# A change to a kernel

A Trainium2 kernel in Tile. Each change is traced through the code before it is run; then its result is given, and at the end why.

## The inputs

From the reference program:

~~~python
kernel_name = 'mk_conv_attn_hybrid_d2_conv_nchw384_d136e6'
~~~

The reference program's inputs, by name, type and shape:

~~~text
x: float32 [4, 384, 32, 32]
L0_conv_x_proj_weight: float32 [4, 44, 384]
L0_conv_dt_projs_weight: float32 [4, 384, 12]
L0_conv_dt_projs_bias: float32 [4, 384]
L0_conv_A_logs: float32 [1536, 16]
L0_conv_Ds: float32 [1536]
L0_conv_ln_weight: float32 [384]
L0_conv_ln_bias: float32 [384]
L1_attn_Wq: float32 [384, 384]
L1_attn_Wk: float32 [384, 384]
L1_attn_Wv: float32 [384, 384]
L1_ffn_gate_w: float32 [384, 4]
L1_ffn_gate_b: float32 [4]
L1_ffn_w1: float32 [4, 384, 1536]
L1_ffn_b1: float32 [4, 1536]
L1_ffn_w2: float32 [4, 1536, 384]
L1_ffn_b2: float32 [4, 384]
~~~

## The kernel

This version passes the check below.

~~~python
from contextlib import ExitStack
import concourse.bass as bass
import concourse.tile as tile
from concourse import mybir
from concourse.masks import make_identity
from concourse._compat import with_exitstack
F32 = mybir.dt.float32
AF = mybir.ActivationFunctionType
ALU = mybir.AluOpType
AX = mybir.AxisListType
PSUM = bass.MemoryType.PSUM
DRAM = bass.MemoryType.DRAM
P = 128
B = 4
C = 384
M = C // P
HW = 32
L = HW * HW
NH = L // 512
K = 4
N = 16
R = 12
E = 4
HID = 4 * C
NF = HID // P
BC0 = 32
XD = BC0 + 2 * N
NEG = -1.0e30
DJ = 32
NI = P // DJ
NQ = N // NI
NJ = P // DJ
NG = C // DJ
PAIRS = ((0, 2), (1, 3))
@with_exitstack
def hybrid_kernel(
    ctx: ExitStack,
    tc: tile.TileContext,
    x: bass.AP,
    w_x: bass.AP,
    w_dt: bass.AP,
    dt_bias: bass.AP,
    a_logs: bass.AP,
    d_skip: bass.AP,
    ln_w: bass.AP,
    ln_b: bass.AP,
    wq: bass.AP,
    wk: bass.AP,
    wv: bass.AP,
    gate_w: bass.AP,
    gate_b: bass.AP,
    w1: bass.AP,
    b1: bass.AP,
    w2: bass.AP,
    b2: bass.AP,
    group: bass.AP,
    out: bass.AP,
):
    nc = tc.nc
    const = ctx.enter_context(tc.tile_pool(name="const", bufs=1))
    dram = ctx.enter_context(tc.tile_pool(name="dram", bufs=1, space=DRAM))
    ident = const.tile([P, P], F32, tag="ident", name="ident")
    make_identity(nc, ident)
    mean_w = const.tile([P, P], F32, tag="mean_w", name="mean_w")
    nc.vector.memset(mean_w, 1.0 / C)
    eps = const.tile([P, 1], F32, tag="eps", name="eps")
    nc.vector.memset(eps, 1e-5)
    x1 = [dram.tile([P, M, L], F32, tag=f"x1_{b}", name=f"x1_{b}") for b in range(B)]
    def layernorm(psum, tmp, dst, src, name):
        mu = psum.tile([P, 512], F32, tag="pm", name=f"mu_{name}")
        for c in range(M):
            nc.tensor.matmul(mu, mean_w, src[:, c, :], start=(c == 0), stop=(c == M - 1))
        nc.vector.tensor_tensor(
            dst, src, mu.unsqueeze(1).to_broadcast([P, M, 512]), ALU.subtract
        )
        sq = tmp.tile([P, M, 512], F32, tag="ln_sq", name=f"sq_{name}")
        nc.scalar.activation(sq, dst, AF.Square)
        var = psum.tile([P, 512], F32, tag="pm", name=f"var_{name}")
        for c in range(M):
            nc.tensor.matmul(var, mean_w, sq[:, c, :], start=(c == 0), stop=(c == M - 1))
        rstd = tmp.tile([P, 512], F32, tag="ln_rstd", name=f"rstd_{name}")
        nc.scalar.activation(rstd, var, AF.Sqrt, bias=eps)
        nc.vector.reciprocal(rstd, rstd)
        nc.vector.tensor_tensor(
            dst, dst, rstd.unsqueeze(1).to_broadcast([P, M, 512]), ALU.mult
        )
    with ExitStack() as ph:
        wts = ph.enter_context(tc.tile_pool(name="s_w", bufs=1))
        one = ph.enter_context(tc.tile_pool(name="s_one", bufs=1))
        two = ph.enter_context(tc.tile_pool(name="s_two", bufs=2))
        bcp = ph.enter_context(tc.tile_pool(name="s_bc", bufs=3))
        dtp = ph.enter_context(tc.tile_pool(name="s_dt", bufs=6))
        hp = ph.enter_context(tc.tile_pool(name="s_h", bufs=4))
        scr = ph.enter_context(tc.tile_pool(name="s_scr", bufs=4, space=DRAM))
        ps_y = ph.enter_context(tc.tile_pool(name="s_psy", bufs=1, space=PSUM))
        ps_b = ph.enter_context(tc.tile_pool(name="s_psb", bufs=2, space=PSUM))
        ps_m = ph.enter_context(tc.tile_pool(name="s_psm", bufs=2, space=PSUM))
        def load_x(b):
            xn = one.tile([P, M, L], F32, tag="xn", name=f"xn_{b}")
            nc.sync.dma_start(xn, x[b].rearrange("(m p) l -> p m l", p=P))
            return xn
        first_x = load_x(0)
        grp = wts.tile([P, M, C], F32, tag="grp", name="grp")
        nc.scalar.dma_start(grp, group.rearrange("(c p) d -> p c d", p=P))
        wx = wts.tile([P, M, K, XD], F32, tag="wx", name="wx")
        nc.scalar.dma_start(wx, w_x.rearrange("(c p) k j -> p c k j", p=P))
        wdt = wts.tile([R, K, C], F32, tag="wdt", name="wdt")
        nc.scalar.dma_start(wdt, w_dt)
        dtb = wts.tile([P, K, M], F32, tag="dtb", name="dtb")
        nc.scalar.dma_start(dtb, dt_bias)
        lnw = wts.tile([P, M], F32, tag="lnw", name="lnw")
        nc.scalar.dma_start(lnw, ln_w)
        lnb = wts.tile([P, M], F32, tag="lnb", name="lnb")
        nc.scalar.dma_start(lnb, ln_b)
        dsk = wts.tile([P, M, K], F32, tag="dsk", name="dsk")
        nc.scalar.dma_start(dsk, d_skip)
        dsum = wts.tile([P, M], F32, tag="dsum", name="dsum")
        nc.vector.tensor_reduce(dsum, dsk, AX.X, ALU.add)
        a_raw = wts.tile([P, K * NG, N], F32, tag="a_raw", name="a_raw")
        for i in range(NI):
            nc.scalar.dma_start(
                a_raw[i * DJ : (i + 1) * DJ], a_logs.rearrange("(g d) n -> d g n", d=DJ)
            )
        a4 = wts.tile([P, K * NG, NQ], F32, tag="a4", name="a4")
        for i in range(NI):
            s = slice(i * DJ, (i + 1) * DJ)
            nc.vector.tensor_copy(
                a4[s], a_raw[s].rearrange("p g (q i) -> p g q i", i=NI)[:, :, :, i]
            )
        nc.scalar.activation(a4, a4, AF.Exp)
        nc.vector.tensor_scalar_mul(a4, a4, -1.0)
        sel = wts.tile([P, DJ], F32, tag="sel", name="sel")
        nc.vector.tensor_reduce(sel, ident.rearrange("p (i d) -> p d i", d=DJ), AX.X, ALU.add)
        def groupnorm(b, xn):
            st = two.tile([P, M, NH, 6], F32, tag="gn_st", name=f"gn_st_{b}")
            mv = two.tile([P, M, 2], F32, tag="gn_mv", name=f"gn_mv_{b}")
            for m in range(M):
                for h in range(NH):
                    nc.vector.bn_stats(st[:, m, h, :], xn[:, m, h * 512 : (h + 1) * 512])
                nc.vector.bn_aggr(mv[:, m, :], st[:, m].rearrange("p h s -> p (h s)"))
            def over_group(v, name):
                ps = ps_m.tile([P, 512], F32, tag="pm", name=f"gn_{name}_{b}")
                for m in range(M):
                    for c in range(M):
                        nc.tensor.matmul(
                            ps[:, m : m + 1],
                            grp[:, c, m * P : (m + 1) * P],
                            v[:, c : c + 1],
                            start=(c == 0),
                            stop=(c == M - 1),
                        )
                return ps[:, :M]
            mean_c = two.tile([P, M], F32, tag="gn_mc", name=f"gn_mc_{b}")
            nc.vector.tensor_copy(mean_c, mv[:, :, 0])
            mean = two.tile([P, M], F32, tag="gn_mean", name=f"gn_mean_{b}")
            nc.vector.tensor_copy(mean, over_group(mean_c, "mean"))
            dev = two.tile([P, M], F32, tag="gn_dev", name=f"gn_dev_{b}")
            nc.vector.tensor_sub(dev, mean_c, mean)
            nc.vector.tensor_mul(dev, dev, dev)
            nc.vector.tensor_add(dev, dev, mv[:, :, 1])
            rstd = two.tile([P, M], F32, tag="gn_rstd", name=f"gn_rstd_{b}")
            nc.scalar.activation(rstd, over_group(dev, "var"), AF.Sqrt, bias=eps)
            nc.vector.reciprocal(rstd, rstd)
            xt = one.tile([P, M, L], F32, tag="xt", name=f"xt_{b}")
            for m in range(M):
                nc.vector.tensor_scalar(
                    xn[:, m, :], xn[:, m, :], mean[:, m : m + 1], rstd[:, m : m + 1],
                    ALU.subtract, ALU.mult,
                )
                nc.scalar.copy(
                    xt[:, m, :].rearrange("p (w h) -> p w h", h=HW),
                    xn[:, m, :].rearrange("p (h w) -> p w h", w=HW),
                )
            return xt
        pend = {}
        def project_x(b, k):
            u = state[b][0] if k % 2 == 0 else state[b][1]
            xd = two.tile([XD, L], F32, tag=f"xd{k // 2}", name=f"xd_{b}_{k}")
            for h in range(NH):
                s = bass.ts(h, 512)
                ps = ps_m.tile([P, 512], F32, tag="pm", name=f"pxd_{b}_{k}_{h}")
                for c in range(M):
                    nc.tensor.matmul(
                        ps[:XD, :], wx[:, c, k, :], u[:, c, s], start=(c == 0), stop=(c == M - 1)
                    )
                nc.scalar.copy(xd[:, s], ps[:XD, :])
            rows = scr.tile([2, N, L], F32, tag="rows", name=f"rows_{b}_{k}")
            nc.sync.dma_start(rows.rearrange("j n l -> (j n) l"), xd[BC0:XD, :])
            dts = scr.tile([2, C, L], F32, tag="dts", name=f"dts_{b}_{k}")
            pend[b, k] = (u, xd, rows, dts)
        def project_dt(b, k, m):
            u, xd, rows, dts = pend[b, k]
            dt = two.tile([P, 2, L], F32, tag="dt", name=f"dt_{b}_{k}_{m}")
            for h in range(NH):
                s = bass.ts(h, 512)
                ps = ps_m.tile([P, 512], F32, tag="pm", name=f"pdt_{b}_{k}_{m}_{h}")
                nc.tensor.matmul(
                    ps, wdt[:, k, m * P : (m + 1) * P], xd[:R, s], start=True, stop=True
                )
                (nc.scalar.activation(dt[:, 0, s], ps, AF.Exp, bias=dtb[:, k, m : m + 1]), nc.scalar.activation(dt[:, 0, s], dt[:, 0, s], AF.Ln, bias=1.0))
            nc.vector.tensor_mul(dt[:, 1, :], dt[:, 0, :], u[:, m, :])
            nc.scalar.dma_start(
                dts[:, m * P : (m + 1) * P, :].rearrange("j p l -> p j l"), dt
            )
        def spread_dt(b, k, g):
            dts = pend[b, k][3]
            out_ = []
            for j, tag in enumerate(("dt4", "du4")):
                t = dtp.tile([P, L], F32, tag=tag, name=f"{tag}_{b}_{k}_{g}")
                src = dts[j, g * DJ : (g + 1) * DJ, :]
                src = bass.AP(tensor=src.tensor, offset=src.offset, ap=[[0, NI], *src.ap])
                nc.sync.dma_start(t, src)
                out_.append(t)
            return out_
        def spread_bc(b, k, m, q):
            rows = pend[b, k][2]
            bc = bcp.tile([P, 2, L], F32, tag="bc", name=f"bc_{b}_{k}_{m}_{q}")
            for j in range(2):
                src = rows[j, q * NI : (q + 1) * NI, :]
                src = bass.AP(
                    tensor=src.tensor, offset=src.offset, ap=[src.ap[0], [0, DJ], src.ap[1]]
                )
                nc.sync.dma_start(bc[:, j, :], src)
            return bc
        def unit(b, k, m, q, j, dt4, du4, bc, y, first, last):
            g = m * NJ + j
            step = -1 if k >= 2 else 1
            name = f"{b}_{k}_{g}_{q}"
            da = two.tile([P, L], F32, tag="da", name=f"da_{name}")
            nc.scalar.activation(da, dt4, AF.Exp, scale=a4[:, k * NG + g, q : q + 1])
            v = ps_b.tile([P, L], F32, tag="v", name=f"v_{name}")
            nc.vector.tensor_tensor(v, du4, bc[:, 0, :], ALU.mult)
            h = hp.tile([P, L], F32, tag="h", name=f"h_{name}")
            nc.vector.tensor_tensor_scan(
                h[:, ::step], da[:, ::step], v[:, ::step], 0.0, op0=ALU.mult, op1=ALU.add
            )
            nc.gpsimd.tensor_tensor(h, h, bc[:, 1, :], ALU.mult)
            for half in range(NH):
                s = bass.ts(half, 512)
                nc.tensor.matmul(
                    y[j * DJ : (j + 1) * DJ, s], sel, h[:, s], start=first, stop=last,
                    tile_position=(0, j * DJ),
                )
        state = {}
        def ready_image(b):
            xn = first_x if b == 0 else load_x(b)
            state[b] = (xn, groupnorm(b, xn))
        def finish(b, yb, xr):
            for h in range(NH):
                s = bass.ts(h, 512)
                layernorm(ps_m, one, yb[:, :, s], yb[:, :, s], f"l0_{b}_{h}")
            for m in range(M):
                nc.scalar.activation(
                    yb[:, m, :], yb[:, m, :], AF.Gelu,
                    bias=lnb[:, m : m + 1], scale=lnw[:, m : m + 1],
                )
                nc.vector.tensor_add(xr[:, m, :], xr[:, m, :], yb[:, m, :])
            nc.scalar.dma_start(x1[b], xr)
        def preparation(b, pair):
            todo = []
            if pair == 0:
                todo.append(lambda: ready_image(b))
            ks = PAIRS[pair]
            for k in ks:
                todo.append(lambda k=k: project_x(b, k))
            for m in range(M):
                for k in ks:
                    todo.append(lambda k=k, m=m: project_dt(b, k, m))
            return todo
        stages = [(b, pair) for b in range(B) for pair in range(2)]
        todo = []
        for f in preparation(*stages[0]):
            f()
        yb = {}
        xr = {}
        for si, (b, pair) in enumerate(stages):
            if si + 1 < len(stages):
                todo.extend(preparation(*stages[si + 1]))
            count = 0
            for m in range(M):
                y = ps_y.tile([P, L], F32, tag="y", name=f"y_{b}_{pair}_{m}")
                for k in PAIRS[pair]:
                    dt4 = [spread_dt(b, k, m * NJ + j) for j in range(NJ)]
                    for q in range(NQ):
                        bc = spread_bc(b, k, m, q)
                        for j in range(NJ):
                            unit(
                                b, k, m, q, j, *dt4[j], bc, y,
                                k == PAIRS[pair][0] and q == 0, k == PAIRS[pair][1] and q == NQ - 1,
                            )
                            count += 1
                            if count % 8 == 4 and todo:
                                todo.pop(0)()
                if pair == 0:
                    if m == 0:
                        yb[b] = one.tile([P, M, L], F32, tag="yb", name=f"yb_{b}")
                        xr[b] = one.tile([P, M, L], F32, tag="xr", name=f"xr_{b}")
                        nc.scalar.dma_start(xr[b], x[b].rearrange("(m p) l -> p m l", p=P))
                    nc.vector.scalar_tensor_tensor(
                        yb[b][:, m, :], state[b][0][:, m, :], dsum[:, m : m + 1], y,
                        ALU.mult, ALU.add,
                    )
                else:
                    v = yb[b][:, m, :].rearrange("p (h w) -> p h w", w=HW)
                    nc.vector.tensor_tensor(
                        v, v, y.rearrange("p (w h) -> p h w", h=HW), ALU.add
                    )
            if pair == 1:
                todo.insert(0, lambda b=b: finish(b, yb[b], xr[b]))
        for f in todo:
            f()
    keep = ctx.enter_context(tc.tile_pool(name="keep", bufs=1))
    t2 = keep.tile([P, M, B * L], F32, tag="t2", name="t2")
    with ExitStack() as ph:
        wts = ph.enter_context(tc.tile_pool(name="a_w", bufs=1))
        one = ph.enter_context(tc.tile_pool(name="a_one", bufs=1))
        two = ph.enter_context(tc.tile_pool(name="a_two", bufs=2))
        small = ph.enter_context(tc.tile_pool(name="a_small", bufs=4))
        ps_m = ph.enter_context(tc.tile_pool(name="a_psm", bufs=2, space=PSUM))
        ps_s = ph.enter_context(tc.tile_pool(name="a_pss", bufs=2, space=PSUM))
        ps_t = ph.enter_context(tc.tile_pool(name="a_pst", bufs=1, space=PSUM))
        ps_o = ph.enter_context(tc.tile_pool(name="a_pso", bufs=1, space=PSUM))
        wqkv = wts.tile([P, 3, M, C], F32, tag="wqkv", name="wqkv")
        for j, src in enumerate((wq, wk, wv)):
            nc.scalar.dma_start(wqkv[:, j], src.rearrange("(c p) d -> p c d", p=P))
        causal = wts.tile([P, P], F32, tag="causal", name="causal")
        nc.gpsimd.memset(causal, 0.0)
        nc.gpsimd.affine_select(
            out=causal, in_=causal, compare_op=ALU.is_ge, fill=NEG, base=0,
            pattern=[[-1, P]], channel_multiplier=1,
        )
        scale = float(C) ** -0.5
        def load_t(b):
            xb = two.tile([P, M, L], F32, tag="xb", name=f"xb_{b}")
            nc.sync.dma_start(xb, x1[b])
            return xb
        nxt = load_t(0)
        for b in range(B):
            xb = nxt
            if b + 1 < B:
                nxt = load_t(b + 1)
            xn = one.tile([P, M, L], F32, tag="axn", name=f"axn_{b}")
            for h in range(NH):
                s = bass.ts(h, 512)
                layernorm(ps_m, two, xn[:, :, s], xb[:, :, s], f"at_{b}_{h}")
            qt = one.tile([P, M, L], F32, tag="qt", name=f"qt_{b}")
            kt = one.tile([P, M, L], F32, tag="kt", name=f"kt_{b}")
            for j, dst in ((0, qt), (1, kt)):
                for m in range(M):
                    for h in range(NH):
                        s = bass.ts(h, 512)
                        ps = ps_m.tile([P, 512], F32, tag="pm", name=f"pqk_{b}_{j}_{m}_{h}")
                        for c in range(M):
                            nc.tensor.matmul(
                                ps, wqkv[:, j, c, m * P : (m + 1) * P], xn[:, c, s],
                                start=(c == 0), stop=(c == M - 1),
                            )
                        if j == 0:
                            nc.scalar.copy(dst[:, m, s], ps)
                        else:
                            nc.vector.tensor_copy(dst[:, m, s], ps)
            vt = one.tile([P, L // P, C], F32, tag="vt", name=f"vt_{b}")
            for i in range(L // P):
                ps = ps_m.tile([P, 512], F32, tag="pm", name=f"pv_{b}_{i}")
                for c in range(M):
                    nc.tensor.matmul(
                        ps[:, :C], xn[:, c, i * P : (i + 1) * P], wqkv[:, 2, c, :],
                        start=(c == 0), stop=(c == M - 1),
                    )
                nc.vector.tensor_copy(vt[:, i, :], ps[:, :C])
            for h in range(NH):
                pt = two.tile([P, L // P, 512], F32, tag="pt", name=f"pt_{b}_{h}")
                for q in range(4):
                    i = 4 * h + q
                    wd = (i + 1) * P
                    ss = ps_s.tile([P, L], F32, tag="ss", name=f"ss_{b}_{i}")
                    for o in range(0, wd, 512):
                        e = min(wd, o + 512)
                        for c in range(M):
                            nc.tensor.matmul(
                                ss[:, o:e], qt[:, c, i * P : (i + 1) * P], kt[:, c, o:e],
                                start=(c == 0), stop=(c == M - 1),
                            )
                    nc.vector.tensor_add(ss[:, i * P : wd], ss[:, i * P : wd], causal)
                    nb = small.tile([P, 1], F32, tag="nb", name=f"nb_{b}_{i}")
                    nc.vector.tensor_reduce(nb, ss[:, :wd], AX.X, ALU.max)
                    nc.vector.tensor_scalar_mul(nb, nb, -scale)
                    pr = two.tile([P, L], F32, tag="pr", name=f"pr_{b}_{i}")
                    rs = small.tile([P, 1], F32, tag="rs", name=f"rs_{b}_{i}")
                    nc.scalar.activation(
                        pr[:, :wd], ss[:, :wd], AF.Exp, bias=nb, scale=scale, accum_out=rs
                    )
                    nc.vector.reciprocal(rs, rs)
                    nc.vector.tensor_scalar_mul(pr[:, :wd], pr[:, :wd], rs)
                    for j0 in range(0, i + 1, 4):
                        nj = min(4, i + 1 - j0)
                        tp = ps_t.tile([P, 4, P], F32, tag="tp", name=f"tp_{b}_{i}_{j0}")
                        for j in range(nj):
                            nc.tensor.transpose(
                                tp[:, j, :], pr[:, (j0 + j) * P : (j0 + j + 1) * P], ident
                            )
                        nc.any.tensor_copy(
                            pt[:, j0 : j0 + nj, q * P : (q + 1) * P], tp[:, :nj, :]
                        )
                nj = 4 * h + 4
                for m in range(M):
                    po = ps_o.tile([P, 512], F32, tag="po", name=f"po_{b}_{h}_{m}")
                    for j in range(nj):
                        o = max(0, j - 4 * h) * P
                        nc.tensor.matmul(
                            po[:, o:], vt[:, j, m * P : (m + 1) * P], pt[:, j, o:],
                            start=(j == 0), stop=(j == nj - 1),
                        )
                    nc.vector.tensor_add(
                        t2[:, m, b * L + h * 512 : b * L + (h + 1) * 512],
                        xb[:, m, h * 512 : (h + 1) * 512], po,
                    )
    with ExitStack() as ph:
        one = ph.enter_context(tc.tile_pool(name="f_one", bufs=1))
        two = ph.enter_context(tc.tile_pool(name="f_two", bufs=2))
        wp = ph.enter_context(tc.tile_pool(name="f_w", bufs=2))
        hid = ph.enter_context(tc.tile_pool(name="f_h", bufs=4))
        ps_m = ph.enter_context(tc.tile_pool(name="f_psm", bufs=1, space=PSUM))
        ps_h = ph.enter_context(tc.tile_pool(name="f_psh", bufs=3, space=PSUM))
        ps_o = ph.enter_context(tc.tile_pool(name="f_pso", bufs=4, space=PSUM))
        gw = one.tile([P, M, E], F32, tag="gw", name="gw")
        nc.scalar.dma_start(gw, gate_w.rearrange("(c p) e -> p c e", p=P))
        gb = one.tile([P, E], F32, tag="gb", name="gb")
        nc.scalar.dma_start(gb, gate_b.partition_broadcast(P))
        b1s = one.tile([P, E, NF], F32, tag="b1s", name="b1s")
        nc.scalar.dma_start(b1s, b1)
        b2s = one.tile([P, E, M], F32, tag="b2s", name="b2s")
        nc.scalar.dma_start(b2s, b2)
        def load_expert(e):
            w1s = wp.tile([P, M, HID], F32, tag="w1s", name=f"w1s_{e}")
            nc.sync.dma_start(w1s, w1[e].rearrange("(c p) f -> p c f", p=P))
            w2s = wp.tile([P, NF, C], F32, tag="w2s", name=f"w2s_{e}")
            nc.sync.dma_start(w2s, w2[e].rearrange("(f p) d -> p f d", p=P))
            return w1s, w2s
        weights = {0: load_expert(0), 1: load_expert(1)}
        NT = B * L
        NC = NT // 512
        NTT = NT // P
        xn = one.tile([P, M, NT], F32, tag="fxn", name="fxn")
        sc = one.tile([P, NTT, E], F32, tag="sc", name="sc")
        for h in range(NC):
            s = bass.ts(h, 512)
            layernorm(ps_m, two, xn[:, :, s], t2[:, :, s], f"ff_{h}")
            pg = ps_h.tile([P, 512], F32, tag="ph", name=f"pg_{h}")
            for q in range(4):
                i = 4 * h + q
                for c in range(M):
                    nc.tensor.matmul(
                        pg[:, q * E : (q + 1) * E], xn[:, c, i * P : (i + 1) * P], gw[:, c, :],
                        start=(c == 0), stop=(c == M - 1),
                    )
            nc.vector.tensor_tensor(
                sc[:, 4 * h : 4 * h + 4, :],
                pg[:, : 4 * E].rearrange("p (q e) -> p q e", e=E),
                gb.unsqueeze(1).to_broadcast([P, 4, E]),
                ALU.add,
            )
        def spread(v):
            return v.unsqueeze(2).to_broadcast([P, NTT, E])
        red = one.tile([P, NTT], F32, tag="red", name="red")
        nc.vector.tensor_reduce(red, sc, AX.X, ALU.max)
        nc.vector.tensor_tensor(sc, sc, spread(red), ALU.subtract)
        nc.scalar.activation(sc, sc, AF.Exp)
        nc.vector.tensor_reduce(red, sc, AX.X, ALU.add)
        nc.vector.reciprocal(red, red)
        nc.vector.tensor_tensor(sc, sc, spread(red), ALU.mult)
        cnt = one.tile([P, NTT, E], F32, tag="cnt", name="cnt")
        cmp = one.tile([P, NTT, E], F32, tag="cmp", name="cmp")
        nc.vector.memset(cnt, 0.0)
        for d in range(E):
            other = sc[:, :, d : d + 1]
            if d > 0:
                nc.vector.tensor_tensor(
                    cmp[:, :, :d], other.to_broadcast([P, NTT, d]), sc[:, :, :d], ALU.is_gt
                )
                nc.vector.tensor_add(cnt[:, :, :d], cnt[:, :, :d], cmp[:, :, :d])
            if d < E - 1:
                nc.vector.tensor_tensor(
                    cmp[:, :, d + 1 :], other.to_broadcast([P, NTT, E - 1 - d]),
                    sc[:, :, d + 1 :], ALU.is_ge,
                )
                nc.vector.tensor_add(cnt[:, :, d + 1 :], cnt[:, :, d + 1 :], cmp[:, :, d + 1 :])
        mk = one.tile([P, NTT, E], F32, tag="mk", name="mk")
        nc.vector.scalar_tensor_tensor(mk, cnt, 1.5, sc, ALU.is_lt, ALU.mult)
        nc.vector.tensor_reduce(red, mk, AX.X, ALU.add)
        nc.vector.tensor_scalar_add(red, red, 1e-9)
        nc.vector.reciprocal(red, red)
        nc.vector.tensor_tensor(mk, mk, spread(red), ALU.mult)
        acc = {}
        def hidden(e, h, f):
            ph_ = ps_h.tile([P, 512], F32, tag="ph", name=f"ph_{e}_{h}_{f}")
            w1s = weights[e][0]
            for c in range(M):
                nc.tensor.matmul(
                    ph_, w1s[:, c, f * P : (f + 1) * P], xn[:, c, h * 512 : (h + 1) * 512],
                    start=(c == 0), stop=(c == M - 1),
                )
            ht = hid.tile([P, 512], F32, tag="ht", name=f"ht_{e}_{h}_{f}")
            nc.scalar.activation(ht, ph_, AF.Gelu, bias=b1s[:, e, f : f + 1])
            return ht
        def project(e, h, f, ht):
            w2s = weights[e][1]
            s = bass.ts(h, 512)
            if f == 0:
                acc["y"] = [
                    ps_o.tile([P, 512], F32, tag="po", name=f"fy_{e}_{h}_{m}") for m in range(M)
                ]
                pw = ps_m.tile([P, 512], F32, tag="pm", name=f"pw_{e}_{h}")
                for q in range(4):
                    nc.tensor.matmul(
                        pw[:, q * P : (q + 1) * P],
                        mk[:, 4 * h + q, e : e + 1].to_broadcast([P, P]), ident,
                        start=True, stop=True,
                    )
                acc["w"] = two.tile([P, 512], F32, tag="tw", name=f"tw_{e}_{h}")
                nc.vector.tensor_copy(acc["w"], pw)
            for m in range(M):
                nc.tensor.matmul(
                    acc["y"][m], w2s[:, f, m * P : (m + 1) * P], ht,
                    start=(f == 0), stop=(f == NF - 1),
                )
            if f == NF - 1:
                for m in range(M):
                    tmp = two.tile([P, 512], F32, tag="fo", name=f"fo_{e}_{h}_{m}")
                    nc.vector.scalar_tensor_tensor(
                        tmp, acc["y"][m], b2s[:, e, m : m + 1], acc["w"], ALU.add, ALU.mult
                    )
                    nc.gpsimd.tensor_tensor(t2[:, m, s], t2[:, m, s], tmp, ALU.add)
                if e == E - 1:
                    b, o = h // NH, (h % NH) * 512
                    nc.sync.dma_start(
                        out[b, :, o : o + 512].rearrange("(m p) l -> p m l", p=P), t2[:, :, s]
                    )
                if h == NC - 1 and e + 2 < E:
                    weights[e + 2] = load_expert(e + 2)
        pending = None
        for e in range(E):
            for h in range(NC):
                for f in range(NF):
                    ht = hidden(e, h, f)
                    if pending is not None:
                        project(*pending)
                    pending = (e, h, f, ht)
        project(*pending)
def kernel(**inputs):
    import numpy as np
    import concourse.bacc as bacc
    from concourse.bass_utils import run_bass_kernel_spmd
    g = {n: np.asarray(v) for n, v in inputs.items()}
    f32 = np.float32
    def tiled(v):
        v = v.reshape(*v.shape[:-1], -1, P)
        return np.moveaxis(v, -1, 0)
    wx = np.zeros((C, K, XD), f32)
    proj = np.transpose(g["L0_conv_x_proj_weight"], (2, 0, 1))
    wx[:, :, :R] = proj[:, :, :R]
    wx[:, :, BC0:] = proj[:, :, R:]
    channel = np.arange(C) // (C // 32)
    group = np.where(channel[:, None] == channel[None, :], f32(32.0 / C), f32(0.0)).astype(f32)
    arrays = {
        "x": g["x"].reshape(B, C, L),
        "w_x": wx,
        "w_dt": np.transpose(g["L0_conv_dt_projs_weight"], (2, 0, 1)),
        "dt_bias": tiled(g["L0_conv_dt_projs_bias"]),
        "a_logs": g["L0_conv_A_logs"],
        "d_skip": np.transpose(tiled(g["L0_conv_Ds"].reshape(K, C)), (0, 2, 1)),
        "ln_w": tiled(g["L0_conv_ln_weight"]),
        "ln_b": tiled(g["L0_conv_ln_bias"]),
        "wq": g["L1_attn_Wq"],
        "wk": g["L1_attn_Wk"],
        "wv": g["L1_attn_Wv"],
        "gate_w": g["L1_ffn_gate_w"],
        "gate_b": g["L1_ffn_gate_b"],
        "w1": g["L1_ffn_w1"],
        "b1": tiled(g["L1_ffn_b1"]),
        "w2": g["L1_ffn_w2"],
        "b2": tiled(g["L1_ffn_b2"]),
        "group": group,
    }
    nc = bacc.Bacc("TRN2", target_bir_lowering=False, num_devices=1)
    in_map, args = {}, []
    for name, a in arrays.items():
        a = np.ascontiguousarray(a)
        in_map[f"in_{name}"] = a
        args.append(
            nc.dram_tensor(f"in_{name}", a.shape, mybir.dt.from_np(a.dtype), kind="ExternalInput").ap()
        )
    args.append(nc.dram_tensor("out_0", (B, C, L), F32, kind="ExternalOutput").ap())
    with tile.TileContext(nc) as tc:
        hybrid_kernel(tc, *args)
    r = run_bass_kernel_spmd(nc, [in_map], core_ids=[0])
    return r.results[0]["out_0"].reshape(B, C, HW, HW)
~~~

## The check

Each version is built for the chip and then run in the instruction-level simulator with its race detector on. The run must end, and the outputs must be finite and agree with the reference within bounds. A version can fail by a data race, a semaphore race, a deadlock, NaN or inf, wrong values, a read of memory that it has not written, or a refusal by the build. The simulator fills memory that was never written with NaN and refuses most reads of bytes that still belong to an earlier tile. Tile gives a tile its slot at its first write; tiles of one tag take their slots in the order in which the code first writes them, while other ready work may be reordered; a deadlock over slots is found when the kernel is built. The race detector takes semaphore waits and drains, with what follows from them, as order. Queue order serves between TensorE's matmuls and transposes, except in the row-tile case below; on another engine it does not order a compute instruction's write after an earlier compute instruction's read, whatever the distance. It also counts as data races, when nothing orders them, two engines on one PSUM bank and 32-partition quadrant, reads included; two matmuls from different row tiles of one tiling mode into one bank and quadrant; and two Pool instructions in which different Q7 cores both read or both write the same 16 partitions, the cores being counted from each operand's start partition. A wait on an engine's compute instruction covers its earlier compute instructions. Most reads of SBUF or PSUM bytes last written under another tensor's name are refused, padding included.

## Change 1, to the kernel above

~~~diff
--- before.py
+++ after.py
@@ -91,6 +91,7 @@
         bcp = ph.enter_context(tc.tile_pool(name="s_bc", bufs=3))
         dtp = ph.enter_context(tc.tile_pool(name="s_dt", bufs=6))
         hp = ph.enter_context(tc.tile_pool(name="s_h", bufs=4))
+        dap = ph.enter_context(tc.tile_pool(name="s_da", bufs=3))
         scr = ph.enter_context(tc.tile_pool(name="s_scr", bufs=4, space=DRAM))
         ps_y = ph.enter_context(tc.tile_pool(name="s_psy", bufs=1, space=PSUM))
         ps_b = ph.enter_context(tc.tile_pool(name="s_psb", bufs=2, space=PSUM))
@@ -116,21 +117,24 @@
         nc.scalar.dma_start(dsk, d_skip)
         dsum = wts.tile([P, M], F32, tag="dsum", name="dsum")
         nc.vector.tensor_reduce(dsum, dsk, AX.X, ALU.add)
-        a_raw = wts.tile([P, K * NG, N], F32, tag="a_raw", name="a_raw")
+        a_raw = one.tile([P, K * NG, N], F32, tag="xt", name="a_raw")
         for i in range(NI):
-            nc.scalar.dma_start(
-                a_raw[i * DJ : (i + 1) * DJ], a_logs.rearrange("(g d) n -> d g n", d=DJ)
+            nc.scalar.dma_start(a_raw[i::NI], a_logs.rearrange("(g d) n -> d g n", d=DJ))
+        nc.scalar.activation(a_raw, a_raw, AF.Exp)
+        state_i = wts.tile([P, NI], F32, tag="state_i", name="state_i")
+        nc.vector.tensor_reduce(
+            state_i, ident.rearrange("p (d i) -> p i d", i=NI), AX.X, ALU.add
+        )
+        nc.vector.tensor_scalar_mul(state_i, state_i, -1.0)
+        a4 = wts.tile([P, K * NG, NQ], F32, tag="a4", name="a4")
+        nc.vector.memset(a4, 0.0)
+        for i in range(NI):
+            nc.vector.scalar_tensor_tensor(
+                a4, a_raw.rearrange("p g (q i) -> p g q i", i=NI)[:, :, :, i],
+                state_i[:, i : i + 1], a4, ALU.mult, ALU.add,
             )
-        a4 = wts.tile([P, K * NG, NQ], F32, tag="a4", name="a4")
-        for i in range(NI):
-            s = slice(i * DJ, (i + 1) * DJ)
-            nc.vector.tensor_copy(
-                a4[s], a_raw[s].rearrange("p g (q i) -> p g q i", i=NI)[:, :, :, i]
-            )
-        nc.scalar.activation(a4, a4, AF.Exp)
-        nc.vector.tensor_scalar_mul(a4, a4, -1.0)
         sel = wts.tile([P, DJ], F32, tag="sel", name="sel")
-        nc.vector.tensor_reduce(sel, ident.rearrange("p (i d) -> p d i", d=DJ), AX.X, ALU.add)
+        nc.vector.tensor_reduce(sel, ident.rearrange("p (d i) -> p d i", i=NI), AX.X, ALU.add)
         def groupnorm(b, xn):
             st = two.tile([P, M, NH, 6], F32, tag="gn_st", name=f"gn_st_{b}")
             mv = two.tile([P, M, 2], F32, tag="gn_mv", name=f"gn_mv_{b}")
@@ -208,7 +212,7 @@
             for j, tag in enumerate(("dt4", "du4")):
                 t = dtp.tile([P, L], F32, tag=tag, name=f"{tag}_{b}_{k}_{g}")
                 src = dts[j, g * DJ : (g + 1) * DJ, :]
-                src = bass.AP(tensor=src.tensor, offset=src.offset, ap=[[0, NI], *src.ap])
+                src = bass.AP(tensor=src.tensor, offset=src.offset, ap=[src.ap[0], [0, NI], src.ap[1]])
                 nc.sync.dma_start(t, src)
                 out_.append(t)
             return out_
@@ -217,30 +221,49 @@
             bc = bcp.tile([P, 2, L], F32, tag="bc", name=f"bc_{b}_{k}_{m}_{q}")
             for j in range(2):
                 src = rows[j, q * NI : (q + 1) * NI, :]
-                src = bass.AP(
-                    tensor=src.tensor, offset=src.offset, ap=[src.ap[0], [0, DJ], src.ap[1]]
-                )
+                src = bass.AP(tensor=src.tensor, offset=src.offset, ap=[[0, DJ], *src.ap])
                 nc.sync.dma_start(bc[:, j, :], src)
             return bc
-        def unit(b, k, m, q, j, dt4, du4, bc, y, first, last):
+        def front(t):
+            b, k, m, q, j = t["at"]
             g = m * NJ + j
-            step = -1 if k >= 2 else 1
-            name = f"{b}_{k}_{g}_{q}"
-            da = two.tile([P, L], F32, tag="da", name=f"da_{name}")
-            nc.scalar.activation(da, dt4, AF.Exp, scale=a4[:, k * NG + g, q : q + 1])
-            v = ps_b.tile([P, L], F32, tag="v", name=f"v_{name}")
-            nc.vector.tensor_tensor(v, du4, bc[:, 0, :], ALU.mult)
-            h = hp.tile([P, L], F32, tag="h", name=f"h_{name}")
+            name = t["name"] = f"{b}_{k}_{g}_{q}"
+            t["da"] = dap.tile([P, L], F32, tag="da", name=f"da_{name}")
+            nc.scalar.activation(t["da"], t["dt4"], AF.Exp, scale=a4[:, k * NG + g, q : q + 1])
+            t["v"] = ps_b.tile([P, L], F32, tag="v", name=f"v_{name}")
+            return nc.vector.tensor_tensor(t["v"], t["du4"], t["bc"][:, 0, :], ALU.mult)
+        def middle(t):
+            step = -1 if t["at"][1] >= 2 else 1
+            t["h"] = hp.tile([P, L], F32, tag="h", name=f"h_{t['name']}")
             nc.vector.tensor_tensor_scan(
-                h[:, ::step], da[:, ::step], v[:, ::step], 0.0, op0=ALU.mult, op1=ALU.add
+                t["h"][:, ::step], t["da"][:, ::step], t["v"][:, ::step], 0.0,
+                op0=ALU.mult, op1=ALU.add,
             )
-            nc.gpsimd.tensor_tensor(h, h, bc[:, 1, :], ALU.mult)
+        def back(t, after):
+            h, j = t["h"], t["at"][4]
+            product = nc.gpsimd.tensor_tensor(h, h, t["bc"][:, 1, :], ALU.mult)
+            if after is not None:
+                tc.add_manual_dep(
+                    product.ins, after.ins.name,
+                    mybir.DependencyInfo(mybir.DependencyClass.Sync, mybir.DependencyReason.DATA),
+                    reason="beside a scan",
+                )
             for half in range(NH):
                 s = bass.ts(half, 512)
                 nc.tensor.matmul(
-                    y[j * DJ : (j + 1) * DJ, s], sel, h[:, s], start=first, stop=last,
-                    tile_position=(0, j * DJ),
-                )
+                    t["y"][j * DJ : (j + 1) * DJ, s], sel, h[:, s],
+                    start=t["first"], stop=t["last"], tile_position=(0, j * DJ),
+                )
+            if t["then"] is not None:
+                t["then"]()
+        flow = []
+        def push(t):
+            flow.append(t)
+            done = front(t) if t is not None else None
+            if len(flow) > 2 and flow[-3] is not None:
+                back(flow[-3], done)
+            if len(flow) > 1 and flow[-2] is not None:
+                middle(flow[-2])
         state = {}
         def ready_image(b):
             xn = first_x if b == 0 else load_x(b)
@@ -277,6 +300,20 @@
             if si + 1 < len(stages):
                 todo.extend(preparation(*stages[si + 1]))
             count = 0
+            def evict(b=b, pair=pair, m=0, y=None):
+                if pair == 0:
+                    nc.vector.scalar_tensor_tensor(
+                        yb[b][:, m, :], state[b][0][:, m, :], dsum[:, m : m + 1], y,
+                        ALU.mult, ALU.add,
+                    )
+                    return
+                v = yb[b][:, m, :].rearrange("p (h w) -> p h w", w=HW)
+                nc.vector.tensor_tensor(v, v, y.rearrange("p (w h) -> p h w", h=HW), ALU.add)
+                if m == M - 1:
+                    todo.insert(0, lambda: finish(b, yb[b], xr[b]))
+            if pair == 0:
+                yb[b] = one.tile([P, M, L], F32, tag="yb", name=f"yb_{b}")
+                xr[b] = one.tile([P, M, L], F32, tag="xr", name=f"xr_{b}")
             for m in range(M):
                 y = ps_y.tile([P, L], F32, tag="y", name=f"y_{b}_{pair}_{m}")
                 for k in PAIRS[pair]:
@@ -284,29 +321,20 @@
                     for q in range(NQ):
                         bc = spread_bc(b, k, m, q)
                         for j in range(NJ):
-                            unit(
-                                b, k, m, q, j, *dt4[j], bc, y,
-                                k == PAIRS[pair][0] and q == 0, k == PAIRS[pair][1] and q == NQ - 1,
-                            )
+                            last = k == PAIRS[pair][1] and q == NQ - 1
+                            push(dict(
+                                at=(b, k, m, q, j), dt4=dt4[j][0], du4=dt4[j][1], bc=bc, y=y,
+                                first=k == PAIRS[pair][0] and q == 0, last=last,
+                                then=(lambda m=m, y=y, f=evict: f(m=m, y=y))
+                                if last and j == NJ - 1 else None,
+                            ))
                             count += 1
                             if count % 8 == 4 and todo:
                                 todo.pop(0)()
-                if pair == 0:
-                    if m == 0:
-                        yb[b] = one.tile([P, M, L], F32, tag="yb", name=f"yb_{b}")
-                        xr[b] = one.tile([P, M, L], F32, tag="xr", name=f"xr_{b}")
-                        nc.scalar.dma_start(xr[b], x[b].rearrange("(m p) l -> p m l", p=P))
-                    nc.vector.scalar_tensor_tensor(
-                        yb[b][:, m, :], state[b][0][:, m, :], dsum[:, m : m + 1], y,
-                        ALU.mult, ALU.add,
-                    )
-                else:
-                    v = yb[b][:, m, :].rearrange("p (h w) -> p h w", w=HW)
-                    nc.vector.tensor_tensor(
-                        v, v, y.rearrange("p (w h) -> p h w", h=HW), ALU.add
-                    )
-            if pair == 1:
-                todo.insert(0, lambda b=b: finish(b, yb[b], xr[b]))
+            if pair == 0:
+                nc.scalar.dma_start(xr[b], x[b].rearrange("(m p) l -> p m l", p=P))
+        push(None)
+        push(None)
         for f in todo:
             f()
     keep = ctx.enter_context(tc.tile_pool(name="keep", bufs=1))
~~~

### Trace

1. The hunks in order.
- New pool `s_da`, bufs=3, for tag `da`, which leaves `two` (2 slots).
- `a_raw` moves to pool `one`, tag `xt`, and is loaded by `a_raw[i::NI]`. `a4` is built from the mask `state_i`. `sel` is regrouped as `(d i)`.
- `spread_dt`: the broadcast `[0, NI]` becomes the middle dim.
- `spread_bc`: the broadcast `[0, DJ]` becomes the outer dim.
- `unit` is split into `front`, `middle` and `back`, skewed by `push`, with a manual Sync edge.
- `evict` is deferred into `back`; `yb` and `xr` are declared at stage start.
- The `xr` load moves to the end of a pair-0 stage; two `push(None)` calls drain the flow.

2. Layout. The new partition is p = d·4 + i.
- `dt4` source dims are [32 rows][0×4][L], so p holds channel p//4.
- `bc` source dims are [0×32][4 rows][L], so p holds state q·4 + p%4.
- `sel[p,d]` sums `ident[p, 4d+i]` over i and is 1 for d = p//4. `state_i[p,i]` is −1 for i = p%4.
- `a4[p,g,q]` = −exp(`a_raw[p,g,4q+p%4]`), given that `a_raw[p]` holds channel p//4.
All five agree.

3. Is `a_raw[i::NI]` a sound DMA destination? Dim 0 steps 4 partitions, 32 times: 0,4,…,124 for i=0, and 3,…,127 for i=3. The Trainium skill, "DMA: Bandwidth & Descriptors", says the descriptor generator takes the partition from dim 0 only and mis-addresses partition steps in later dims. Here the step is in dim 0; the later dims g and n stay inside the 768-element row. The one-row-step rule is stated for compute engines, and these read `a_raw` whole. The four DMAs cover all 128 partitions disjointly before the Exp. How the builder and the race detector treat a strided partition slice is not printed, so this remains a risk and not a finding.

4. Tag `xt`, one slot. `a_raw` is written first. Its last readers are the four `scalar_tensor_tensor` calls, which need only `ident`, `a_logs` and `a4`. `xt_0` is written later in `groupnorm(0)`, fully, under its own name. No cycle forms there. All SBUF operands of those four calls start at partition 0, and `a4` is cleared by `memset` before its first read.

5. Space. `da` grows from 2 to 3 slots (+4096 B); `a_raw` leaves `wts` (−3072 B); `state_i` is small. In KiB per partition: `one` 48+6+2 = 56; `two` has xd 16, dt 16 and small tiles; `bc` 24; `dtp` 48; `h` 16; `da` 12; `wts` about 4.5+3+6+0.75+1; `const` about 1. The total is near 205 KiB against roughly 208, so it is redone in bytes:
57344 + 32768 + 24576 + 49152 + 16384 + 12288 = 192512. `wts`: 4608 + 3072 + 6144 + 768 + 128 = 14720, plus six small tiles, at most 768. `const`: 1024 + 128 at most. The groupnorm tiles: 2×(256 + 5×128) = 1792 at most. The sum is at most 210944, below the roughly 208 KiB (about 212992). PSUM is unchanged at 2+4+2 = 8 banks.

6. The skew. Push n emits front(n), back(n−2), middle(n−1).
- Tag `v` has 2 slots. front(n) needs v(n−2) released, and middle(n−2) was emitted in push n−1.
- `da(n)` needs middle(n−3); `h(n−1)` needs back(n−5). Both come earlier.
- The manual edge makes product(n−2) wait on front(n), which is emitted just before it.
- `bc` has 3 slots. The tile for quad Q needs quad Q−3 released, twelve units back at its start.
- `dt4`/`du4` have 6 slots, and their only readers are fronts, all emitted before the next `spread_dt`.
- `y` has one slot. With N the last unit of m, back(N) and its evict come in push N+2; back(N+1), the first write of the next `y`, comes in push N+3. Fronts N+1 to N+3 do not touch `y`.
The `start`/`stop` flags and the per-quadrant groups keep their order. At the drain, flow[-3] yields the last two backs with `after=None`.

7. Todo timing. A stage has 3×2×4×4 = 96 pushes, with pops at counts 4, 12, …, 92: twelve.
- Stage (0,0) holds 8 items: `project_x(0,1)`, `project_x(0,3)` and six `project_dt`.
- Stage (0,1) starts with 9 items, `ready_image(1)` first. The m=2 evict of (0,0) is emitted at count 2, reading `state[0][0]`, which is `xn_0`. `ready_image(1)` pops at count 4, and its `load_x` writes the `xn` slot after that reader.
- Stage (1,0): at count 2 the m=2 evict of (0,1) runs `todo.insert(0, …finish…)`, and it pops at count 4.
The last `finish` is inserted by the second `push(None)` and run by the closing loop. Every preparation ends inside its stage.

8. Which `yb` does a deferred call see? The dicts are keyed by b, and `evict` binds `b=b, pair=pair`; the `then` lambda binds `f=evict`, `m`, `y` at push time. The inner `lambda: finish(b, yb[b], xr[b])` closes over evict's own b. So `yb[0]` and `xr[0]` are used even after `yb[1]` is declared.

9. One-slot tags `yb` and `xr`. `yb_1` is declared at the start of (1,0), while `yb_0` still has accesses to come. The slot is taken at the first write. For `yb_1` that is evict m=0 in push 34, after `finish(0)` at count 4. `xr_1` is written at the end of (1,0), after `finish(0)` issued `dma_start(x1[b], xr)`. `xr_b` is loaded a full stage before its `finish` reads it. Nothing that `finish(0)` needs depends on `yb_1` or `xr_1`.

10. Neighbours on one engine. The Pool products h·C run on different `h` tiles with all operands from partition 0, so each core keeps its own 16 partitions. `evict` on VectorE reads one PSUM input, `y`, after the matmuls of back(N), tracked on the tile. `v` is touched by VectorE alone. The scan reads `da` from SBUF and `v` from PSUM, and both were fully written by front.

11. Scratch tiles. `rows` and `dts` are DRAM tiles, of pool `s_scr`. The DMAs that read a stage's `rows` and `dts` are all emitted within that stage; only on-chip tiles are deferred across the boundary.

12. Weighing. The layout is consistent, each slot chain points backwards in code order, and space fits by about 2 KiB or more. The riskiest new access is `dma_start(a_raw[i::NI], …)`. Its partition step lies in dim 0 and the four loads cover every partition before `activation(a_raw, a_raw, AF.Exp)`. A refusal or a reported overlap there is possible but follows from no printed line. The manual edge is the second risk, and its target is always emitted earlier. The forecast is a pass.

Verdict before the run: it passes the check (chance of passing: 66 in 100).

### Result

The version passed the check.

## Why change 1 passed

A near version read memory that it had not written, or went out of bounds:

~~~text
RuntimeError: Attempt to read data for sbuf tensor yb_0_283 (id: 37) accessed memory that's uninitialized
~~~

From that version to this one:

~~~diff
--- before.py
+++ after.py
@@ -326,5 +326,5 @@
                                 at=(b, k, m, q, j), dt4=dt4[j][0], du4=dt4[j][1], bc=bc, y=y,
                                 first=k == PAIRS[pair][0] and q == 0, last=last,
-                                then=(lambda m=m, y=y: evict(m=m, y=y))
+                                then=(lambda m=m, y=y, f=evict: f(m=m, y=y))
                                 if last and j == NJ - 1 else None,
                             ))
~~~

The delicate place is the skew in `push`: `back(flow[-3], done)` emits a unit two pushes late, so the `m=2` eviction of a stage is traced in the second push of the next stage, after `def evict(b=b, pair=pair, m=0, y=None)` has been rebound. The rule comes from the code: a lambda looks a name up when called and fixes a default when made. `f=evict` keeps each stage's own `evict`.

The near version calls `evict(m=m, y=y)` by name. The last eviction of stage (0,0) then runs the `pair == 1` branch, so the `scalar_tensor_tensor` that first writes `yb[b][:, m, :]` for `b=0`, `m=2` is never emitted. `tensor_tensor(v, v, ...)` reads that slice of `yb_0` unwritten, as the message says: "yb_0_283 ... uninitialized". The message names no instruction; this add is likely the reader. That branch also queues `finish` a stage early, whose `layernorm` reads the same slice and whose `tensor_add` uses `xr`.

The earlier passing kernel evicted inline after each `m` loop, so no eviction crossed a stage. On a chip the near version would add to stale SBUF bytes (not run).

The trace in hindsight. The forecast was right. Step 8 decided it: `f=evict` is bound at push time, and step 7 placed the `m=2` eviction in the second push of the next stage (its "count 2"; `count` still reads 1 during that push). Step 8 worked through only the change of `b`, not the (0,0) to (0,1) boundary, where `pair` alone changes. Step 3 rested on unprinted builder behaviour for `a_raw[i::NI]`, which step 12 ranked riskiest and which passed; step 5 guessed tile padding and took 212992 from the roughly 208 KiB usable per partition that the Trainium skill, "SBUF — State Buffer", gives. The pass settles that the build and simulator accept the strided loads, the manual edge and the space; the chip was not run.

To carry over. When a software pipeline defers a callback past a loop boundary, check that the callback binds the per-iteration function and variables as defaults, and trace which version runs for the last units of a stage. Then confirm that the first write of each slice is still emitted before its first read.
